# A change to a kernel

A Trainium2 kernel in raw Bass. Each change is traced through the code before it is run; then its result is given, and at the end why.

## The inputs

From the reference program:

~~~python
kernel_name = 'mk_pixart_resid_d4_seqx_r8_13fe7b'
~~~

The reference program's inputs, by name, type and shape:

~~~text
x: float32 [2, 512, 128]
ctx_1024: float32 [2, 77, 128]
condB_tau: float32 [2]
fside_BxS2_0: float32 [2, 77]
condB_pt: float32 [2]
_lenS2: int32 [2]
L0_xcond_Wq: float32 [128, 128]
L0_xcond_bq: float32 [128]
L0_xcond_Wk: float32 [128, 128]
L0_xcond_bk: float32 [128]
L0_xcond_Wv: float32 [128, 128]
L0_xcond_bv: float32 [128]
L0_xcond_Wo: float32 [128, 128]
L0_xcond_bo: float32 [128]
L0_ffn_Wr: float32 [128, 8]
L0_ffn_W1: float32 [8, 128, 512]
L0_ffn_b1: float32 [8, 512]
L0_ffn_W2: float32 [8, 512, 128]
L0_ffn_b2: float32 [8, 128]
L1_xcond_Wq: float32 [128, 128]
L1_xcond_bq: float32 [128]
L1_xcond_Wk: float32 [128, 128]
L1_xcond_bk: float32 [128]
L1_xcond_Wv: float32 [128, 128]
L1_xcond_bv: float32 [128]
L1_xcond_Wo: float32 [128, 128]
L1_xcond_bo: float32 [128]
L1_ffn_router_w: float32 [16, 128]
L1_ffn_gate_up_proj: float32 [16, 128, 256]
L1_ffn_down_proj: float32 [16, 128, 128]
L1_ffn_shared_gate_w: float32 [512, 128]
L1_ffn_shared_up_w: float32 [512, 128]
L1_ffn_shared_down_w: float32 [128, 512]
L2_xcond_W_a: float32 [128, 128]
L2_xcond_W_c: float32 [128, 256]
L2_ffn_sg: float32 [352, 128]
L2_ffn_su: float32 [352, 128]
L2_ffn_sd: float32 [128, 352]
L2_ffn_rg: float32 [7, 352, 128]
L2_ffn_ru: float32 [7, 352, 128]
L2_ffn_rd: float32 [7, 128, 352]
L2_ffn_wr: float32 [7, 128]
L2_ffn_rb: float32 [7]
L3_xcond_Wq: float32 [128, 128]
L3_xcond_bq: float32 [128]
L3_xcond_Wk: float32 [128, 128]
L3_xcond_bk: float32 [128]
L3_xcond_Wv: float32 [128, 128]
L3_xcond_bv: float32 [128]
L3_xcond_Wo: float32 [128, 128]
L3_xcond_bo: float32 [128]
L3_ffn_wqkv: float32 [2, 128, 1536]
L3_ffn_q_scale: float32 [2, 64]
L3_ffn_k_scale: float32 [2, 64]
L3_ffn_wo: float32 [2, 512, 128]
L3_ffn_ln_g: float32 [2, 128]
L3_ffn_ln_b: float32 [2, 128]
L3_ffn_w1: float32 [2, 128, 682]
L3_ffn_b1: float32 [2, 682]
L3_ffn_w2: float32 [2, 341, 128]
L3_ffn_b2: float32 [2, 128]
~~~

## The kernel

This version passes the check below. Parts that the changes do not touch are left out, as marked.

~~~python
from contextlib import ExitStack
import numpy as np
import concourse.bass as bass
from concourse import mybir
F32 = mybir.dt.float32
F32R = mybir.dt.float32r
BF16 = mybir.dt.bfloat16
U32 = mybir.dt.uint32
I32 = mybir.dt.int32
ACT = mybir.ActivationFunctionType
ALU = mybir.AluOpType
AX = mybir.AxisListType
P = 128
B = 2
S = 512
T = B * S
NT = T // P
HT = NT // B
L = 77
EPS = 1e-5
H = 16
DK = P // H
G = 4
HG = H // G
GW = HG * L
NC = -(-H * L // P)
VW = H * (DK + 1)
VG = B * NC // 4
RING = 3
WMAX = 1088
UB = 4
LH = 8
LD = 64
INNER = LH * LD
WIN = 64
QK_SCALE = 8.0
DEPTH = 2
CH3 = 3
L3W = 3 * INNER + 4 * P + 2 * CH3 * P + CH3 * P
C_ID = 0
C_KM = C_ID + P
C_DM = C_KM + HG
C_VM = C_DM + 2
C_IO = C_VM + B * NC * H
C_SH = C_IO + L + 1
C_SE = C_SH + P
C_MS = C_SE + P
NCONST = C_MS + P + WIN
V_BQ = 0
V_BK = V_BQ + 3 * G
V_BV = V_BK + 3 * G
V_B1 = V_BV + 3
V_B2 = V_B1 + 32
V_LG = V_B2 + 8
V_LB = V_LG + DEPTH
# ... lines 56 to 58 left out
V_TAU = V_B23 + DEPTH
V_DEL = V_TAU + B * L
V_PT = V_DEL + B * L
V_RB = V_PT + B
V_QS = V_RB + 8
NVEC = V_QS + DEPTH * 4 * LD
NROW = 3 * P
MOE = ("gelu", "top1", "top2")
def moe_plan():
    plans = []
    first = 0
    for kind, experts, chunks in (("gelu", 8, 4), ("top1", 4 + 16, 1), ("top2", 8, 3)):
        units = [(e, b, c) for e in range(experts) for b in range(B) for c in range(chunks)]
        plans.append(dict(kind=kind, experts=experts, chunks=chunks, first=first, units=units))
        first += experts
    return plans, first
class Count:
    def __init__(self, engine, semaphore):
        self.engine, self.semaphore, self.value = engine, semaphore, 0
    def done(self, instruction):
        self.value += 1
        instruction.then_inc(self.semaphore, 1)
    def wait(self):
        self.engine.wait_ge(self.semaphore, self.value)
def build(nc, d, out, stages):
    plans, n_ring = moe_plan()
    ctx = ExitStack()
    with ctx:
        def sb(name, shape, dt=F32, where=None):
            return (where or ctx).enter_context(nc.sbuf_tensor(name, shape, dt))
        def sem(name):
            return ctx.enter_context(nc.semaphore(name))
        ps = ctx.enter_context(nc.psum_tensor("ps", [P, 8, S], F32))
        bank = [ps[:, i, :] for i in range(8)]
        x = sb("x", [P, NT, P])
        xn = sb("xn", [P, NT, P])
        x_hi = sb("x_hi", [P, T], F32R)
        x_lo = sb("x_lo", [P, T], F32R)
        cst = sb("cst", [P, NCONST])
        vec = sb("vec", [P, NVEC])
# ... lines 99 to 103 left out
        mhalf = sb("mhalf", [P, 16])
# ... lines 105 to 119 left out
        wq_hi = sb("wq_hi", [P, G * 96], F32R, early)
        wq_lo = sb("wq_lo", [P, G * 96], F32R, early)
# ... lines 122 to 143 left out
        att = ExitStack()
        qs = sb("qs", [P, G, T], F32R, att)
# ... lines 146 to 231 left out
        ATT_HEAD = (0, 2, 6)
        MOE_HEAD = (1, 3, 5)
# ... lines 234 to 236 left out
        n_ring = sum(p["experts"] for m, p in enumerate(plans) if ("moe", m) in order)
        WIDTH = (1024, 384, 1088)
        before = {st: 2 * n for n, st in enumerate(order)}
# ... lines 240 to 248 left out
        V_BANK = (0, 1, 2, 3, 7)
        v_stage = [ytmp[:, 0, :], ytmp[:, 1, :], gate[:, 0, :], gate[:, 1, :], gate[:, 2, :]]
        LAG = {"gelu": 2, "top1": 3, "top2": 2, "geglu": 2}
        def half(t, b):
            return t[:, b * S:(b + 1) * S]
        def tiles(b):
            return range(HT * b, HT * (b + 1))
        def first_of_group(kind, e, c):
            return c == 0 and (kind != "top1" or e in (0, 4))
        def last_of_group(kind, chunks, e, c):
            return c == chunks - 1 and (kind != "top1" or e in (3, 19))
        def group_of(kind, e, b):
            if kind == "top1":
                return (0 if e < 4 else 2) + b
            return 2 * e + b
        def rows_of(kind, c):
            return 96 if kind == "top2" and c == 2 else P
        def hid_cols(kind, c, up):
            if kind == "gelu":
                return c * P
            if kind == "top1":
                return up * P
            return up * 352 + c * P
        def out_cols(kind, c):
            return {"gelu": 512, "top1": 256, "top2": 704}[kind] + c * P
        def w3_parts(layer, c0, width):
            if layer == 1 and c0 >= 3 * INNER:
                w = slice(c0 - 3 * INNER, c0 - 3 * INNER + width)
                return w3b_hi[:, w], w3b_lo[:, w]
            return w3_hi[:, c0:c0 + width], w3_lo[:, c0:c0 + width]
        block = ctx.enter_context(nc.Block())
        @block.sync
        def _(sp):
            sp.dma_start(cst[:, :], d["consts"]).then_inc(s["ld_cst"], 16)
            sp.dma_start(x[:, :, :], d["x"]).then_inc(s["ld_x"], 16)
            sp.dma_start(vec[:, :], d["vec"]).then_inc(s["ld_cst"], 16)
            sp.dma_start(ctxT[:, :], d["ctxT"]).then_inc(s["ld_ctx"], 16)
            sp.dma_start(aw[:, 0, :], d["aw"][:, 0, :]).then_inc(s["ld_aw"], 16)
            sp.dma_start(ctx_rep[:, :, :], d["ctx_rep"]).then_inc(s["ld_ctx"], 16)
            sp.dma_start(rows[:, :], d["rows"]).then_inc(s["ld_ctx"], 16)
            sp.dma_start(rw[:, :], d["rw"]).then_inc(s["ld_rw"], 16)
            sp.dma_start(aw[:, 1:3, :], d["aw"][:, 1:3, :]).then_inc(s["ld_aw_more"], 16)
            sp.dma_start(l2w[:, :], d["l2w"]).then_inc(s["ld_l2"], 16)
            sp.dma_start(ctx_n[:, :, :], d["ctx_n"]).then_inc(s["ld_l2"], 16)
            sp.dma_start(slen[:, :], d["slen"]).then_inc(s["ld_l2"], 16)
            for n in range(n_ring):
                if n >= RING:
                    sp.wait_ge(s["wlo_ready"], n - RING + 1)
                m = 0 if n < 8 else 1 if n < 28 else 2
                width = WIDTH[m]
                src = d["w" + str(m)][n - plans[m]["first"]]
                sp.dma_start(w_raw[:, n % RING, 0:width], src).then_inc(s_w[n % RING], 16)
            for layer in range(DEPTH):
                if ("loc", layer) not in order:
                    continue
                if layer == 0:
                    sp.wait_ge(s["wlo_ready"], n_ring)
                    sp.wait_ge(s["out_ps"], sum(n_units))
                else:
                    sp.wait_ge(s["w3lo_ready"], 2)
                sp.dma_start(w3_raw[:, 0:3 * INNER], d["w3"][layer, :, 0:3 * INNER]).then_inc(s["ld_w3"], 16)
                sp.dma_start(w3_raw[:, 3 * INNER:L3W], d["w3"][layer, :, 3 * INNER:L3W]).then_inc(s["ld_w3"], 16)
                if layer == 0:
                    sp.wait_ge(s["x_added"], before[("loc", 0)])
                    sp.dma_start(rope_raw[:, :, :, :], d["rope"]).then_inc(s["ld_rope"], 16)
            for b in range(B):
                sp.wait_ge(s["x_added"], 2 * len(order) - B + b + 1)
                sp.dma_start(out[:, 4 * b:4 * b + 4, :], x[:, 4 * b:4 * b + 4, :]).then_inc(s["stored"], 16)
            sp.wait_ge(s["stored"], 16 * B)
        @block.tensor
        def _(pe):
            def three(dst, a_h, a_l, b_h, b_l, start=True, stop=True):
                pe.matmul(dst, a_h, b_h, start=start, stop=False)
                pe.matmul(dst, a_l, b_h, start=False, stop=False)
                return pe.matmul(dst, a_h, b_l, start=False, stop=stop)
            def turn_x(ln, jx, b):
                pe.wait_ge(s["xn_ready"], 2 * ln + b + 1)
                for k, t in enumerate(tiles(b)):
                    last = pe.transpose(bank[6 + b][:, k * P:(k + 1) * P], xn[:, t, :], ident)
                last.then_inc(s["xT_ps"], 1)
            def head(ln, jx):
                for b in range(B):
                    turn_x(ln, jx, b)
            def attention(i):
                j = ATT_HEAD[i]
                if i == 0:
                    pe.wait_ge(s["ld_cst"], 32)
                    pe.wait_ge(s["ld_ctx"], 48)
                    pe.wait_ge(s["pool_set"], 2)
                else:
                    pe.wait_ge(s["x_added"], before[("att", i)])
                pe.wait_ge(s["ld_aw" if i == 0 else "ld_aw_more"], 16)
                for g in range(G):
                    pe.matmul(bank[4 + g // 3][0:96, (g % 3) * B * L:(g % 3 + 1) * B * L],
                              aw[:, i, 384 + 96 * g:480 + 96 * g], ctxT[:, :], start=True, stop=True)
                pe.matmul(bank[5][0:1, 2 * P:3 * P], vec[:, V_BV + i:V_BV + i + 1], aw[:, i, 896:1024],
                          start=True, stop=True).then_inc(s["k_ps"], 1)
                for vg in range(VG):
                    for q in range(4):
                        c = 4 * vg + q
                        last = pe.matmul(bank[V_BANK[vg]][:, q * P:(q + 1) * P],
                                         ctx_rep[:, c // NC, (c % NC) * P:(c % NC + 1) * P],
                                         aw[:, i, 768:896], start=True, stop=True)
                    last.then_inc(s["v_ps"], 1)
                pe.wait_ge(s["v_taken"], VG * (i + 1))
                head(j, j)
                pe.wait_ge(s["wsplit"], i + 1)
                for b in range(B):
                    pe.wait_ge(s["xlo_ready"], 2 * j + b + 1)
                    for g in range(G):
                        if b == 1:
                            pe.wait_ge(s["q_lo"], 8 * i + g + 1)
                        w = slice(96 * g, 96 * g + 96)
                        three(bank[g][0:96, :], wq_hi[:, w], wq_lo[:, w], half(x_hi, b), half(x_lo, b))\
                            .then_inc(s["q_ps"], 1)
                def scores(t):
                    pe.wait_ge(s["q_lo"], 8 * i + (8 if t >= HT or t == 0 else 4))
                    if t == 0:
                        pe.wait_ge(s["k_ready"], i + 1)
                        pe.wait_ge(s["pool_set"], 3 + i)
                    else:
                        pe.wait_ge(s["sub_done"], NT * i + t)
                    for g in range(G):
                        last = pe.matmul(bank[g][:, 0:GW], qs[:, g, t * P:(t + 1) * P], k_st[:, t // HT, g, :],
                                         start=True, stop=True)
                    last.then_inc(s["score_ps"], 1)
                def turn(t):
                    pe.wait_ge(s["exp_done"], NT * i + t + 1)
                    for k in range(3):
                        n = 3 * (NT * i + t) + k
                        if 3 * t + k >= 2:
                            pe.wait_ge(s["pt_ready"], n - 1)
                        for c in range(4 * k, min(4 * k + 4, NC)):
                            last = pe.transpose(bank[4 + n % 2][:, (c % 4) * P:(c % 4 + 1) * P],
                                                e_sb[:, t % 2, c * P:(c + 1) * P], ident)
                        last.then_inc(s["pt_ps"], 1)
                def values(t):
                    pe.wait_ge(s["pt_ready"], 3 * (NT * i + t) + 3)
                    if t == 0:
                        pe.wait_ge(s["v_ready"], VG * (i + 1))
                    if t > 0:
                        pe.wait_ge(s["on_ready"], NT * i + t)
                    for c in range(NC):
                        last = pe.matmul(bank[7][:, 0:VW], pT[:, t % 2, c * P:(c + 1) * P],
                                         v_bd[:, (t // HT) * NC + c, :, :].rearrange("p h d -> p (h d)"),
                                         start=(c == 0), stop=(c == NC - 1))
                    last.then_inc(s["pv_ps"], 1)
                def turn_out(b):
                    pe.wait_ge(s["on_ready"], NT * i + HT * b + HT)
                    if b == 1:
                        pe.wait_ge(s["x_added"], before[("att", i)] + 1)
                    for k, t in enumerate(tiles(b)):
                        last = pe.transpose(bank[6][:, k * P:(k + 1) * P], on[:, t, :], ident)
                    last.then_inc(s["oT_ps"], 1)
                def project(b):
                    pe.wait_ge(s["oT_lo_ready"], 2 * i + b + 1)
                    pe.wait_ge(s["brow_ready"], i + 1)
                    for k in range(HT):
                        c = slice(k * P, (k + 1) * P)
                        pe.matmul(bank[6][:, c], ones[:, :], brow[:, :], start=True, stop=False)
                        last = three(bank[6][:, c], oT_hi[:, c], oT_lo[:, c], wo_hi[:, :], wo_lo[:, :], start=False)
                    last.then_inc(s["ao_ps"], 1)
                scores(0)
                for t in range(NT):
                    if t + 1 < NT:
                        scores(t + 1)
                    turn(t)
                    values(t)
                    if t == 4:
                        turn_out(0)
                    if t == 5:
                        project(0)
                turn_out(1)
                project(1)
            def feed_forward(kind, m, jx, units, chunks, hid_w, out_w):
                lag, ub, gb = LAG[kind], unit_base[m], group_base[m]
                for n in range(len(units) + lag):
                    if n < len(units):
                        e, b, c = units[n]
# ... lines 428 to 439 left out
                        for up in range(1 if kind == "gelu" else 2):
                            h, lo = hid_w(e, c, up)
                            last = three(bank[2 + 2 * (n % 3) + up][0:r, :], h, lo, half(x_hi, b), half(x_lo, b))
                        last.then_inc(s["hid_ps"], 1)
                    if n == 2 and kind != "geglu":
# ... lines 445 to 478 left out
                def hid_w(e, c, up):
                    slot, c0 = (p["first"] + e) % RING, hid_cols(kind, c, up)
                    w = slice(c0, c0 + rows_of(kind, c))
                    return w_hi[:, slot, w], w_lo[:, slot, w]
                def out_w(e, c, r):
                    slot, c0 = (p["first"] + e) % RING, out_cols(kind, c)
                    return w_hi[0:r, slot, c0:c0 + P], w_lo[0:r, slot, c0:c0 + P]
# ... lines 486 to 526 left out
            def local(layer):
# ... lines 528 to 537 left out
                def proj(t, what):
                    c = slice(t * P, (t + 1) * P)
                    if what == 0:
                        pe.wait_ge(s["xlo_ready"], 2 * ja + (2 if t >= HT or t == 0 else 1))
                        pe.wait_ge(s["w3lo_ready"], 2 * layer + 1)
                        if t > 0:
# ... lines 544 to 553 left out
                def turn_qk(t, what):
                    if what == 0:
                        pe.wait_ge(s["qk_ready"], n0 + t + 1)
                    if 2 * t + what > 0:
                        pe.wait_ge(s["qkT_ready"], 2 * (n0 + t) + what)
                    if what == 0 and t > 2:
                        pe.wait_ge(s["olo_ready"], n0 + t - 2)
                    for c in range(4):
                        last = pe.transpose(bank[5][:, c * P:(c + 1) * P], qk[:, t % 2, what, c * P:(c + 1) * P], ident)
                    last.then_inc(s["qkT_ps"], 1)
# ... lines 564 to 577 left out
                def turn_p(q):
                    t, pair = divmod(q, 4)
                    g = 4 * n0 + q
                    pe.wait_ge(s["p3_ready"], g + 1)
                    if q >= 2:
                        pe.wait_ge(s["pT3_odd" if q % 2 else "pT3_even"], g // 2)
                    for hh in range(2):
                        for blk in range(0 if t % HT else 1, 2):
                            k = 2 * hh + blk
                            last = pe.transpose(bank[2 + q % 2][:, k * P:(k + 1) * P],
                                                p3[:, q % 2, hh, blk * P:(blk + 1) * P], ident)
                    last.then_inc(s["pT3_ps"], 1)
# ... lines 590 to 604 left out
                def turn_o(t):
                    pe.wait_ge(s["on3_ready"], n0 + t + 1)
                    pe.wait_ge(s["qkT_ready"], 2 * (n0 + min(t + 2, NT - 1)) + 2)
                    if t > 0:
                        pe.wait_ge(s["olo_ready"], n0 + t)
                    for c in range(4):
                        last = pe.transpose(bank[5][:, c * P:(c + 1) * P], on3[:, t % 2, c * P:(c + 1) * P], ident)
                    last.then_inc(s["o3_ps"], 1)
                def out3(t):
                    pe.wait_ge(s["olo_ready"], n0 + t + 1)
                    pe.wait_ge(s["w3lo_ready"], 2 * layer + 2)
                    pe.wait_ge(s["kr_ready"], n0 + min(t + 4, NT))
                    if t > 0:
                        pe.wait_ge(s["x3_added"], n0 + t)
                    for c in range(4):
                        cc = slice(c * P, (c + 1) * P)
                        last = three(bank[7][:, 0:P], o_hi[:, t % 2, cc], o_lo[:, t % 2, cc],
                                     *w3_parts(layer, 3 * INNER + c * P, P), start=(c == 0), stop=(c == 3))
                    last.then_inc(s["o3_out"], 1)
                def shift(b):
                    pe.wait_ge(s["x3_added"], n0 + HT * (b + 1))
                    if b == 0:
                        pe.wait_ge(s["v3_ready"], n0 + NT)
                    pe.matmul(bank[6 + b][:, 0:HT * 64], cst[:, C_SH:C_SH + P], x[:, HT * b:HT * b + HT, 64:P],
                              start=True, stop=False)
                    pe.matmul(bank[6 + b][:, 64:HT * 64], cst[:, C_SE:C_SE + P], x[:, HT * b:HT * b + HT - 1, 64:P],
                              start=False, stop=True).then_inc(s["shift_ps"], 1)
                pe.wait_ge(s["pool_set"], 6)
                for what in range(3):
                    proj(0, what)
# ... lines 635 to 669 left out
                def hid_w(e, c, up):
                    return w3_parts(layer, 4 * INNER + ((1 - up) * CH3 + c) * P, P)
                def out_w(e, c, r):
                    return w3_parts(layer, 4 * INNER + (2 * CH3 + c) * P, P)
# ... lines 674 to 679 left out
            for what, i in order:
                {"att": attention, "moe": routed, "l2x": lambda i: l2_attention(), "loc": local}[what](i)
        @block.scalar
        def _(act):
            step = Count(act, s["act_step"])
            def split_w(n):
                m = 0 if n < 8 else 1 if n < 28 else 2
                act.wait_ge(s_w[n % RING], 16 * (n // RING + 1))
                if n >= RING:
                    act.wait_ge(s["out_ps"], units_through[n - RING])
                act.activation(w_hi[:, n % RING, 0:WIDTH[m]], w_raw[:, n % RING, 0:WIDTH[m]], ACT.Copy)\
                    .then_inc(s["whi_ready"], 1)
            def head(jx):
                for b in range(B):
                    act.wait_ge(s["xT_ps"], 2 * jx + b + 1)
                    act.activation(half(x_hi, b), bank[6 + b], ACT.Copy).then_inc(s["xhi_ready"], 1)
            def split_w3(layer, part):
                w = (slice(0, 3 * INNER), slice(3 * INNER, L3W))[part]
                act.wait_ge(s["ld_w3"], 32 * (layer + 1))
                act.activation(w3_parts(layer, w.start, w.stop - w.start)[0], w3_raw[:, w], ACT.Copy)\
                    .then_inc(s["w3hi_ready"], 1)
            def attention(i):
                for vg in range(VG):
                    act.wait_ge(s["v_ps"], VG * i + vg + 1)
                    act.activation(v_stage[vg], bank[V_BANK[vg]], ACT.Copy).then_inc(s["v_taken"], 1)
                head(ATT_HEAD[i])
                for n in range(2 * G):
                    b, g = divmod(n, G)
                    act.wait_ge(s["q_ps"], 8 * i + n + 1)
                    if n == 0:
                        act.wait_ge(s["pool_set"], 3 + i)
                    act.activation(half(qs[0:96, g, :], b), bank[g][0:96, :], ACT.Identity,
                                   bias=vec[0:96, V_BQ + G * i + g:V_BQ + G * i + g + 1]).then_inc(s["q_hi"], 1)
                def out_hi(b):
                    act.wait_ge(s["oT_ps"], 2 * i + b + 1)
                    if b == 1:
                        act.wait_ge(s["ao_ps"], 2 * i + 1)
                    act.activation(oT_hi[:, :], bank[6], ACT.Copy).then_inc(s["oT_hi_ready"], 1)
                for t in range(NT):
                    act.wait_ge(s["sub_done"], NT * i + t + 1)
                    act.activation(e_sb[:, t % 2, 0:H * L], e_sb[:, t % 2, 0:H * L], ACT.Exp).then_inc(s["exp_done"], 1)
                    if t == 5:
                        out_hi(0)
                    if i == 2 and t in (2, 3) and ("loc", 0) in order:
                        split_w3(0, t - 2)
                    if t >= 2:
                        act.wait_ge(s["pv_ps"], NT * i + t - 1)
                    for k in range(3):
                        n = 3 * (NT * i + t) + k
                        w = min(4, NC - 4 * k) * P
                        act.wait_ge(s["pt_ps"], n + 1)
                        act.activation(pT[:, t % 2, 4 * k * P:4 * k * P + w], bank[4 + n % 2][:, 0:w], ACT.Copy)\
                            .then_inc(s["pt_ready"], 1)
                out_hi(1)
            def take_h(layer, b):
                jf = 8 + 2 * layer
                act.wait_ge(s["xT_ps"], 2 * jf + b + 1)
                act.activation(ytmp[:, b, :], bank[6 + b], ACT.Identity, bias=vec[:, V_LB + layer:V_LB + layer + 1],
                               scale=vec[:, V_LG + layer:V_LG + layer + 1]).then_inc(s["hF_ready"], 1)
                act.wait_ge(s["hF_ready"], 2 * layer + b + 1)
                act.activation(half(x_hi, b), ytmp[:, b, :], ACT.Copy).then_inc(s["xhi_ready"], 1)
            def feed_forward(kind, m, units):
                ub, pb = unit_base[m], prod_base[m]
                for n in range(len(units) + 1):
                    if kind == "geglu" and n == 2:
                        take_h(m - 3, 1)
                    if n < len(units):
                        e, b, c = units[n]
                        r = rows_of(kind, c)
                        g = ub + n
                        if kind != "geglu" and b == 0 and c == 0 and plans[m]["first"] + e + 1 < n_ring:
                            split_w(plans[m]["first"] + e + 1)
                        routed_top1 = kind == "top1" and e >= 4
                        if routed_top1:
# ... lines 754 to 778 left out
                    if n == 2 and kind != "geglu":
                        ne = 16 if kind == "top1" else 8
                        for hb in range(B):
                            act.wait_ge(s["cT_ps"], 2 * m + hb + 1)
                            act.activation(half(cT[0:ne, :], hb), bank[hb][0:ne, :], ACT.Copy).then_inc(s["cT_ready"], 1)
                        act.wait_ge(s["cT_ready"], 2 * m + 2)
                        for r in range(4):
                            act.dma_start(crow[32 * r:32 * r + 1, 0:ne // 4, :], cT[r:ne:4, :]).then_inc(s["ld_row"], 16)
            def routed(m):
                head(MOE_HEAD[m])
                act.wait_ge(s["rt_sub"], m + 1)
                if m == 1:
                    act.activation(sm[:, 0, :], m8[:, :, 0], ACT.Exp, scale=-1.0).then_inc(s["rt_exp"], 1)
                else:
                    ne = 8 if m == 0 else 7
                    act.activation(lg[:, :, 0:ne], lg[:, :, 0:ne], ACT.Exp).then_inc(s["rt_exp"], 1)
                feed_forward(plans[m]["kind"], m, plans[m]["units"])
# ... lines 796 to 809 left out
            def local(layer):
# ... lines 811 to 820 left out
                def square(t, what):
                    act.wait_ge(s[("q3_ps", "k3_ps")[what]], n0 + t + 1)
                    if t > 0 and what == 0:
                        act.wait_ge(s["ssq_ready"], n0 + t)
                    act.activation(sq[:, what, :], bank[6 + what], ACT.Square).then_inc(s["sq_ready"], 1)
                def take_v(t):
                    act.wait_ge(s["v3_ps"], n0 + t + 1)
                    act.activation(v_all[:, t, :], bank[6], ACT.Copy).then_inc(s["v3_ready"], 1)
                def take_qk(t, what):
                    act.wait_ge(s["qkT_ps"], 2 * (n0 + t) + what + 1)
                    src = bank[5].rearrange("p (c n) -> p c n", c=4)
                    if what:
                        act.activation(kT[:, :, t * P:(t + 1) * P], src, ACT.Copy).then_inc(s["qkT_ready"], 1)
                        return
                    if t == 0:
                        act.wait_ge(s["pool_set"], 6)
                    act.activation(qT[0:LD, t % 2, 0:LH:2, :], src[0:LD], ACT.Copy)
                    act.activation(qT[LD:P, t % 2, 1:LH:2, :], src[LD:P], ACT.Copy).then_inc(s["qkT_ready"], 1)
# ... lines 839 to 851 left out
                def take_p(q):
                    t = q // 4
                    act.wait_ge(s["pT3_ps"], 4 * n0 + q + 1)
                    if q >= 2:
                        act.wait_ge(s["pv3_ps"], 4 * n0 + q - 1)
                    blk = slice(0 if t % HT else 1, 2)
                    src = bank[3].rearrange("p (h k n) -> p h k n", h=2, k=2)[:, :, blk, :]
                    act.activation(pT3[:, 1, :, :].rearrange("p (h k) n -> p h k n", h=2)[:, :, blk, :], src, ACT.Copy)\
                        .then_inc(s["pT3_odd"], 1)
                def out_hi(t):
                    act.wait_ge(s["o3_ps"], n0 + t + 1)
                    if t >= 2:
                        act.wait_ge(s["o3_out"], n0 + t - 1)
                    act.activation(o_hi[:, t % 2, :], bank[5], ACT.Copy).then_inc(s["ohi_ready"], 1)
# ... lines 866 to 896 left out
                feed_forward("geglu", m, [(0, b, c) for b in range(B) for c in range(CH3)])
            if n_ring:
                split_w(0)
            for what, i in order:
                {"att": attention, "moe": routed, "l2x": lambda i: l2_attention(), "loc": local}[what](i)
                if (what, i) == ("att", 0):
                    act.wait_ge(s["gauss_d2"], 1)
                    act.activation(gauss[:, :, :], gauss[:, :, :], ACT.Exp, scale=-1.0 / 128.0)\
                        .then_inc(s["gauss_ready"], 1)
        @block.gpsimd
        def _(pool):
            step = Count(pool, s["pool_step"])
            def split_w(n):
                m = 0 if n < 8 else 1 if n < 28 else 2
                pool.wait_ge(s["whi_ready"], n + 1)
                w = slice(0, WIDTH[m])
                pool.tensor_tensor(w_lo[:, n % RING, w], w_raw[:, n % RING, w], w_hi[:, n % RING, w].bitcast(F32),
                                   ALU.subtract).then_inc(s["wlo_ready"], 1)
            def norm(ln, halves=range(B)):
                for b in halves:
                    pool.wait_ge(s["ve_ready"], 2 * ln + b + 1)
                    pool.tensor_tensor(rstd[:, HT * b:HT * b + HT], ve[:, HT * b:HT * b + HT], mhalf[:, 0:HT], ALU.pow)\
                        .then_inc(s["rstd_ready"], 1)
            def split_w3(layer, part):
                w = (slice(0, 3 * INNER), slice(3 * INNER, L3W))[part]
                pool.wait_ge(s["w3hi_ready"], 2 * layer + part + 1)
                hi, lo = w3_parts(layer, w.start, w.stop - w.start)
                pool.tensor_tensor(lo, w3_raw[:, w], hi.bitcast(F32), ALU.subtract)\
                    .then_inc(s["w3lo_ready"], 1)
            def attention(i):
                if i > 0:
                    pool.wait_ge(s["x_added"], before[("att", i)])
                step.done(pool.memset(e_sb[:, :, H * L:NC * P], 0.0))
                step.wait()
                pool.memset(qs[96:P, :, :].bitcast(F32), 1.0).then_inc(s["pool_set"], 1)
                pool.wait_ge(s["pool_set"], 3 + i)
                norm(ATT_HEAD[i])
                if i == 0:
                    pool.wait_ge(s["ld_cst"], 32)
                for vg in range(VG):
                    pool.wait_ge(s["v_taken"], VG * i + vg + 1)
                    src = v_stage[vg].rearrange("p (c h d) -> p c h d", c=4, h=H)
                    m = cst[:, C_VM + 4 * vg * H:C_VM + 4 * (vg + 1) * H].rearrange("p (c h) -> p c h", c=4)
                    for q in range(4):
                        last = pool.tensor_tensor(v_bd[:, 4 * vg + q, :, 0:DK], src[:, q, :, :],
                                                  m[:, q, :].unsqueeze(2).to_broadcast([P, H, DK]), ALU.mult)
                    last.then_inc(s["v_ready"], 1)
                if i == 2 and ("loc", 0) in order:
                    split_w3(0, 0)
                    split_w3(0, 1)
            def routed(m):
                p = plans[m]
                kind, gb, cb = p["kind"], group_base[m], cb_base[m]
                norm(MOE_HEAD[m])
                skip = {"gelu": 0, "top1": 4, "top2": 1}[kind]
                def weights_of(e):
# ... lines 953 to 955 left out
                    if w >= 2:
                        if kind == "top1":
                            pool.wait_ge(s["scaled"], 2 * (w - 1))
                        else:
                            pool.wait_ge(s["y_taken"], gb + 2 * (e - 1))
                    pool.wait_ge(s["wlo_ready"], min(p["first"] + max(e - 1, 0) + 2, n_ring))
                    if kind != "top1" and e >= 3:
                        pool.wait_ge(s["acc_added"], 14 * (m // 2) + 2 * (e - 2))
# ... lines 964 to 966 left out
                def add(e, b):
                    pool.wait_ge(s["y_taken"], gb + 2 * e + b + 1)
                    pool.tensor_tensor(half(acc, b), half(acc, b), ytmp[:, b, :], ALU.add).then_inc(s["acc_added"], 1)
                for e in range(p["experts"]):
                    if p["first"] + e + 1 < n_ring:
                        split_w(p["first"] + e + 1)
                    if e == 0 and skip == 0:
                        weights_of(0)
# ... lines 975 to 982 left out
            def local(layer):
                n0 = NT * layer
                if layer == 0:
                    pool.wait_ge(s["x_added"], before[("loc", 0)])
                    norm(7)
                    step.done(pool.memset(p3[:, :, :, 0:WIN], 0.0))
                    step.wait()
                    pool.memset(qT[:, :, :, :], 0.0).then_inc(s["pool_set"], 1)
                for t in range(NT):
                    n = n0 + t
# ... lines 993 to 998 left out
                    step.wait()
                    k = qk[:, t % 2, 1, :].rearrange("p (h d) -> p h d", h=LH)
                    pool.tensor_tensor(k, k, rn[:, t % 2, LH:2 * LH].unsqueeze(2).to_broadcast([P, LH, LD]), ALU.mult)\
                        .then_inc(s["qk_ready"], 1)
                norm(8 + layer, (0,))
                if layer == 0 and ("loc", 1) in order:
                    split_w3(1, 0)
                    split_w3(1, 1)
                norm(8 + layer, (1,))
                if layer == 1:
                    pool.wait_ge(s["xn_ready"], 2 * 9 + 2)
                    pool.wait_ge(s["kept"], 1)
                    pool.tensor_tensor(x[:, :, :], x[:, :, :], kept[:, :, :], ALU.add).then_inc(s["kept_added"], 1)
            pool.memset(mhalf[:, :], -0.5).then_inc(s["pool_set"], 1)
            pool.memset(ones[:, :], 1.0).then_inc(s["pool_set"], 1)
            if n_ring:
                split_w(0)
            for what, i in order:
                {"att": attention, "moe": routed, "l2x": lambda i: norm(L2_HEAD), "loc": local}[what](i)
        @block.vector
        def _(dve):
            step = Count(dve, s["dve_step"])
            def then(instruction):
                step.done(instruction)
                step.wait()
            def split_low(dst, full, upper):
                return dve.tensor_tensor(dst, full, upper.bitcast(F32), ALU.subtract)
            def statistics(b):
                for t in tiles(b):
                    last = dve.bn_stats(stats[:, t, 0:6], x[:, t, :])
                then(last)
            def variance(b, width):
                for t in tiles(b):
                    last = dve.bn_aggr(mv[:, t, :], stats[:, t, 0:width])
                then(last)
                dve.tensor_scalar(ve[:, HT * b:HT * b + HT], mv[:, HT * b:HT * b + HT, 1], EPS, None, ALU.add)\
                    .then_inc(s["ve_ready"], 1)
            def normal(ln, b):
                dve.wait_ge(s["rstd_ready"], 2 * ln + b + 1)
                for t in tiles(b):
                    last = dve.tensor_scalar(xn[:, t, :], x[:, t, :], mv[:, t, 0:1], rstd[:, t:t + 1],
                                             ALU.subtract, ALU.mult)
                last.then_inc(s["xn_ready"], 1)
            def low(jx, b):
                dve.wait_ge(s["xhi_ready"], 2 * jx + b + 1)
                split_low(half(x_lo, b), bank[6 + b], half(x_hi, b)).then_inc(s["xlo_ready"], 1)
            def head(ln, jx):
                for b in range(B):
                    statistics(b)
                    variance(b, 6)
                for b in range(B):
                    normal(ln, b)
                for b in range(B):
                    low(jx, b)
            def shifted_statistics(layer, b):
                dve.wait_ge(s["shift_ps"], 2 * layer + b + 1)
                for k, t in enumerate(tiles(b)):
                    dve.bn_stats(stats[:, t, 0:6], x[:, t, 0:64])
                    last = dve.bn_stats(stats[:, t, 6:12], bank[6 + b][:, 64 * k:64 * k + 64])
                then(last)
                variance(b, 12)
            def shifted_norm(layer, b):
                dve.wait_ge(s["rstd_ready"], 2 * (8 + layer) + b + 1)
                for k, t in enumerate(tiles(b)):
                    dve.tensor_scalar(xn[:, t, 0:64], x[:, t, 0:64], mv[:, t, 0:1], rstd[:, t:t + 1],
                                      ALU.subtract, ALU.mult)
                    last = dve.tensor_scalar(xn[:, t, 64:P], bank[6 + b][:, 64 * k:64 * k + 64], mv[:, t, 0:1],
                                             rstd[:, t:t + 1], ALU.subtract, ALU.mult)
                last.then_inc(s["xn_ready"], 1)
            def shifted_low(layer, b):
                dve.wait_ge(s["xhi_ready"], 2 * (8 + 2 * layer) + b + 1)
                split_low(half(x_lo, b), ytmp[:, b, :], half(x_hi, b)).then_inc(s["xlo_ready"], 1)
            def x_tiles(b):
                return x[:, HT * b:HT * b + HT, :].rearrange("p t d -> p (t d)")
            def attention(i):
                w = aw[:, i, :]
                jh = ATT_HEAD[i]
                def keys_full():
                    dve.wait_ge(s["ld_aw" if i == 0 else "ld_aw_more"], 16)
                    dve.tensor_copy(wq_hi[:, :], w[:, 0:384])
                    then(dve.tensor_copy(wo_hi[:, :], w[:, 896:1024]))
                    split_low(wq_lo[:, :], w[:, 0:384], wq_hi[:, :])
                    split_low(wo_lo[:, :], w[:, 896:1024], wo_hi[:, :]).then_inc(s["wsplit"], 1)
                    dve.wait_ge(s["k_ps"], i + 1)
                    for g in range(G):
# ... lines 1084 to 1088 left out
                def keys_stacked():
                    then(dve.tensor_copy(k_x[:, :, :], k_f[:, :, :]))
                    then(split_low(k_x[32:64, :, :], k_f[32:64, :, :], k_x[32:64, :, :]))
                    for g in range(G):
                        src = k_x[:, g, :].bitcast(F32).rearrange("p (b k) -> p b k", b=B)
                        last = dve.tensor_tensor(
                            k_st[0:96, :, g, :].rearrange("p b (j k) -> p b j k", j=HG),
                            src.unsqueeze(2).to_broadcast([96, B, HG, L]),
                            cst[0:96, C_KM:C_KM + HG].unsqueeze(1).unsqueeze(3).to_broadcast([96, B, HG, L]), ALU.mult)
                    last.then_inc(s["k_ready"], 1)
                    dve.tensor_tensor(brow[:, :], bank[5][0:1, 2 * P:3 * P], rows[0:1, i * P:(i + 1) * P], ALU.add)\
                        .then_inc(s["brow_ready"], 1)
                for b in range(B):
                    statistics(b)
                    variance(b, 6)
                keys_full()
                for b in range(B):
                    normal(jh, b)
                low(jh, 0)
                keys_stacked()
                low(jh, 1)
                for n in range(2 * G):
                    b, g = divmod(n, G)
                    dve.wait_ge(s["q_hi"], 8 * i + n + 1)
                    q = half(qs[64:96, g, :], b)
                    dve.scalar_tensor_tensor(out=q, in0=bank[g][64:96, :], scalar=vec[64:96, V_BQ + G * i + g:V_BQ + G * i + g + 1],
                                             in1=q.bitcast(F32), op0=ALU.add, op1=ALU.subtract).then_inc(s["q_lo"], 1)
                def maximum(t):
                    n = NT * i + t
                    sp_ = ps[:, 0:4, 0:GW].rearrange("p g (j k) -> p g j k", j=HG)
                    m = mx[:, t % 2, :].rearrange("p (g j) -> p g j", g=G)
                    dve.wait_ge(s["score_ps"], n + 1)
                    then(dve.tensor_reduce(m, sp_, AX.X, ALU.max))
                    if t >= 2:
                        dve.wait_ge(s["pt_ps"], 3 * (n - 1))
                    dve.tensor_tensor(e_sb[:, t % 2, 0:H * L].rearrange("p (g j k) -> p g j k", g=G, j=HG), sp_,
                                      m.unsqueeze(3).to_broadcast([P, G, HG, L]), ALU.subtract).then_inc(s["sub_done"], 1)
                def normalise(t):
                    dve.wait_ge(s["pv_ps"], NT * i + t + 1)
                    o = bank[7][:, 0:VW].rearrange("p (h d) -> p h d", h=H)
                    then(dve.reciprocal(rsum[:, t % 2, :], o[:, :, DK]))
                    dve.tensor_tensor(on[:, t, :].rearrange("p (h d) -> p h d", h=H), o[:, :, 0:DK],
                                      rsum[:, t % 2, :].unsqueeze(2).to_broadcast([P, H, DK]), ALU.mult)\
                        .then_inc(s["on_ready"], 1)
                def out_lo(b):
                    dve.wait_ge(s["oT_hi_ready"], 2 * i + b + 1)
                    split_low(oT_lo[:, :], bank[6], oT_hi[:, :]).then_inc(s["oT_lo_ready"], 1)
                def add(b):
                    dve.wait_ge(s["ao_ps"], 2 * i + b + 1)
                    dve.tensor_tensor(x_tiles(b), x_tiles(b), bank[6], ALU.add).then_inc(s["x_added"], 1)
                for t in range(NT):
                    maximum(t)
                    if t >= 1:
                        normalise(t - 1)
                    if t == 5:
                        out_lo(0)
                    if t == 6:
                        add(0)
                normalise(NT - 1)
                out_lo(1)
                add(1)
                dve.wait_ge(s["x_added"], before[("att", i)] + 2)
            def feed_forward(kind, m, units, chunks):
                ub, pb, gb = unit_base[m], prod_base[m], group_base[m]
                lag = LAG[kind]
                def lower(u, full):
                    r = rows_of(kind, units[u][2])
                    k = (ub + u) % UB
                    split_low(a_lo[0:r, k, :], full[0:r, (ub + u) % 3, :], a_hi[0:r, k, :]).then_inc(s["alo_ready"], 1)
                def take_y(e, b):
# ... lines 1159 to 1162 left out
                    if kind == "geglu":
                        v = V_B23 + m - 3
                        i_ = dve.tensor_scalar(half(acc, b), bank[b], vec[:, v:v + 1], None, ALU.add)
                    elif kind == "top1":
                        i_ = dve.tensor_copy(half(acc, b) if e < 4 else ytmp[:, b, :], bank[b])
                    elif w < 0:
                        i_ = dve.tensor_copy(half(acc, b), bank[b])
                    else:
                        dve.wait_ge(s["cb_ready"], cb_base[m] + w + 1)
                        if e >= 2:
                            dve.wait_ge(s["acc_added"], 14 * (m // 2) + 2 * (e - 2) + b + 1)
                        dst = half(acc, b) if e == 0 else ytmp[:, b, :]
                        if kind == "gelu":
                            i_ = dve.scalar_tensor_tensor(out=dst, in0=bank[b], scalar=vec[:, V_B2 + e:V_B2 + e + 1],
                                                          in1=half(cB[:, w % 2, :], b), op0=ALU.add, op1=ALU.mult)
                        else:
                            i_ = dve.tensor_tensor(dst, bank[b], half(cB[:, w % 2, :], b), ALU.mult)
                    i_.then_inc(s["y_taken"], 1)
                for n in range(len(units) + lag + 1):
# ... lines 1182 to 1292 left out
            def l2_attention():
# ... lines 1294 to 1305 left out
                for b in range(B):
# ... lines 1307 to 1312 left out
                    then(dve.tensor_reduce(l2m[:, 0, ts], z, AX.X, ALU.max))
                    dve.tensor_tensor(z, z, every(l2m[:, 0, ts]), ALU.subtract).then_inc(s["s_sub"], 1)
                dve.wait_ge(s["gauss_ready"], 1)
                for b in range(B):
# ... lines 1317 to 1347 left out
                def scale_tables(layer):
                    for k in range(4):
                        v = V_QS + (4 * layer + k) * LD
                        last = dve.tensor_tensor(rope[:, k, :, :], rope_raw[:, k, :, :],
                                                 vec[:, v:v + LD].unsqueeze(1).to_broadcast([P, HT, LD]), ALU.mult)
                    then(last)
# ... lines 1354 to 1364 left out
                def rotate(t, what):
                    dve.wait_ge(s["sq_ready"], 2 * (n0 + t) + what + 1)
                    if what == 0 and t > 0:
                        dve.wait_ge(s["qk_ready"], n0 + t)
                    src = bank[6 + what].rearrange("p (h d) -> p h d", h=LH)
                    swapped = bank[6 + what].rearrange("p (h a d) -> p h a d", h=LH, a=2)[:, :, ::-1, :]
                    c, sn = rope[:, 2 * what, t % HT, :], rope[:, 2 * what + 1, t % HT, :]
                    dve.tensor_tensor(r1[:, what, :].rearrange("p (h d) -> p h d", h=LH), src,
                                      c.unsqueeze(1).to_broadcast([P, LH, LD]), ALU.mult)
                    dve.tensor_tensor(r2[:, what, :].rearrange("p (h a d) -> p h a d", h=LH, a=2), swapped,
                                      sn.rearrange("p (a d) -> p a d", a=2).unsqueeze(1).to_broadcast([P, LH, 2, LD // 2]),
                                      ALU.mult).then_inc(s[("rot_ready", "kr_ready")[what]], 1)
                def norms(t):
                    n = n0 + t
                    dve.wait_ge(s["sq_ready"], 2 * n + 2)
                    if t >= 1:
                        dve.wait_ge(s["qk_ready"], n)
                    then(dve.tensor_reduce(ssq[:, t % 2, :], sq[:, :, :].rearrange("p w (h d) -> p (w h) d", h=LH),
                                           AX.X, ALU.add))
                    dve.tensor_scalar(ssq[:, t % 2, :], ssq[:, t % 2, :], 1e-24, None, ALU.max).then_inc(s["ssq_ready"], 1)
                def query_scale(t):
                    dve.wait_ge(s["qk_ready"], n0 + t + 1)
                    if t >= 2:
                        dve.wait_ge(s["p3_ready"], 4 * (n0 + t) - 4)
                    dve.tensor_scalar(rq[:, t % 2, 0, :], rn[:, t % 2, 0:LH], QK_SCALE, None, ALU.mult)
                    then(dve.tensor_scalar(rq[:, t % 2, 1, :], rn[:, t % 2, 0:LH], -QK_SCALE, None, ALU.mult))
                def maximum(q):
                    t, pair = divmod(q, 4)
                    w = P + (WIN if t % HT else 0)
                    dve.wait_ge(s["sim_ps"], 4 * n0 + q + 1)
                    h = slice(2 * pair, 2 * pair + 2)
                    then(dve.tensor_reduce(mx3[:, t % 2, h],
                                           bank[q % 2][:, 0:384].rearrange("p (h k) -> p h k", h=2)[:, :, 0:w], AX.X, ALU.max))
                    dve.tensor_tensor(nb3[:, t % 2, h], mx3[:, t % 2, h], rq[:, t % 2, 1, h], ALU.mult)\
                        .then_inc(s["nb_ready"], 1)
                def normalise(t):
                    dve.wait_ge(s["pv3_ps"], 4 * (n0 + t) + 4)
                    if t >= 2:
                        dve.wait_ge(s["o3_ps"], n0 + t - 1)
                    then(dve.reciprocal(rs3[:, t % 2, :], sum3[:, t % 2, :]))
                    dve.tensor_tensor(on3[:, t % 2, :].rearrange("p (h d) -> p h d", h=LH),
                                      bank[4].rearrange("p (h d) -> p h d", h=LH),
                                      rs3[:, t % 2, :].unsqueeze(2).to_broadcast([P, LH, LD]), ALU.mult)\
                        .then_inc(s["on3_ready"], 1)
                def out_lo(t):
                    dve.wait_ge(s["ohi_ready"], n0 + t + 1)
                    split_low(o_lo[:, t % 2, :], bank[5], o_hi[:, t % 2, :]).then_inc(s["olo_ready"], 1)
                def add(t):
                    dve.wait_ge(s["o3_out"], n0 + t + 1)
                    dve.tensor_tensor(x[:, t, :], x[:, t, :], bank[7][:, 0:P], ALU.add).then_inc(s["x3_added"], 1)
# ... lines 1415 to 1535 left out
def lay_out(a):
# ... lines 1537 to 1543 left out
    rep[:, :, :H * L] = np.tile(cT, (1, 1, H))
    d["ctx_rep"] = rep
    d["ctx_n"] = c.transpose(1, 0, 2)
    att = ("L0", "L1", "L3")
    aw = np.zeros((P, 3, 1024), f)
    vec = np.zeros((P, NVEC), f)
    rows = np.zeros((1, NROW), f)
    def stack(w):
        return np.repeat(w.reshape(-1, G, 1, 32), 3, axis=2).reshape(-1, G * 96)
# ... lines 1553 to 1623 left out
STAGES = 9
def kernel(**inputs):
    import concourse.bacc as bacc
    from concourse.bass_utils import run_bass_kernel_spmd
    nc = bacc.Bacc("TRN2", target_bir_lowering=False, num_devices=1)
    arrays = {f"in_{k}": v for k, v in lay_out({k: np.asarray(v) for k, v in inputs.items()}).items()}
    d = {k[3:]: nc.dram_tensor(k, v.shape, mybir.dt.from_np(v.dtype), kind="ExternalInput").ap() for k, v in arrays.items()}
    out = nc.dram_tensor("out", (P, NT, P), F32, kind="ExternalOutput").ap()
    build(nc, d, out, STAGES)
    r = run_bass_kernel_spmd(nc, [arrays], core_ids=[0])
    return np.asarray(r.results[0]["out"]).transpose(1, 0, 2).reshape(B, S, P)
~~~

## The check

Each version is built for the chip and then run in the instruction-level simulator with its race detector on. The run must end, and the outputs must be finite and agree with the reference within bounds. A version can fail by a data race, a semaphore race, a deadlock, NaN or inf, wrong values, a read of memory that it has not written, or a refusal by the build. The simulator fills memory that was never written with NaN and refuses most reads of bytes that still belong to an earlier tile.

## Change 1, to the kernel above

~~~diff
--- before.py
+++ after.py
@@ -352,21 +352,22 @@
                     last.then_inc(s["v_ps"], 1)
                 pe.wait_ge(s["v_taken"], VG * (i + 1))
                 head(j, j)
-                pe.wait_ge(s["wsplit"], i + 1)
-                for b in range(B):
+                def queries(b):
+                    pe.wait_ge(s["wsplit"], i + 1)
                     pe.wait_ge(s["xlo_ready"], 2 * j + b + 1)
+                    if b == 1:
+                        pe.wait_ge(s["k_ready"], i + 1)
                     for g in range(G):
-                        if b == 1:
-                            pe.wait_ge(s["q_lo"], 8 * i + g + 1)
                         w = slice(96 * g, 96 * g + 96)
-                        three(bank[g][0:96, :], wq_hi[:, w], wq_lo[:, w], half(x_hi, b), half(x_lo, b))\
+                        three(bank[4 * b + g][0:96, :], wq_hi[:, w], wq_lo[:, w], half(x_hi, b), half(x_lo, b))\
                             .then_inc(s["q_ps"], 1)
                 def scores(t):
-                    pe.wait_ge(s["q_lo"], 8 * i + (8 if t >= HT or t == 0 else 4))
                     if t == 0:
+                        pe.wait_ge(s["q_lo"], 8 * i + 4)
                         pe.wait_ge(s["k_ready"], i + 1)
                         pe.wait_ge(s["pool_set"], 3 + i)
                     else:
+                        pe.wait_ge(s["q_lo"], 8 * i + 8)
                         pe.wait_ge(s["sub_done"], NT * i + t)
                     for g in range(G):
                         last = pe.matmul(bank[g][:, 0:GW], qs[:, g, t * P:(t + 1) * P], k_st[:, t // HT, g, :],
@@ -408,7 +409,9 @@
                         pe.matmul(bank[6][:, c], ones[:, :], brow[:, :], start=True, stop=False)
                         last = three(bank[6][:, c], oT_hi[:, c], oT_lo[:, c], wo_hi[:, :], wo_lo[:, :], start=False)
                     last.then_inc(s["ao_ps"], 1)
+                queries(0)
                 scores(0)
+                queries(1)
                 for t in range(NT):
                     if t + 1 < NT:
                         scores(t + 1)
@@ -708,7 +711,7 @@
                     act.wait_ge(s["q_ps"], 8 * i + n + 1)
                     if n == 0:
                         act.wait_ge(s["pool_set"], 3 + i)
-                    act.activation(half(qs[0:96, g, :], b), bank[g][0:96, :], ACT.Identity,
+                    act.activation(half(qs[0:96, g, :], b), bank[n][0:96, :], ACT.Identity,
                                    bias=vec[0:96, V_BQ + G * i + g:V_BQ + G * i + g + 1]).then_inc(s["q_hi"], 1)
                 def out_hi(b):
                     act.wait_ge(s["oT_ps"], 2 * i + b + 1)
@@ -924,13 +927,13 @@
                 pool.tensor_tensor(lo, w3_raw[:, w], hi.bitcast(F32), ALU.subtract)\
                     .then_inc(s["w3lo_ready"], 1)
             def attention(i):
+                norm(ATT_HEAD[i])
                 if i > 0:
                     pool.wait_ge(s["x_added"], before[("att", i)])
                 step.done(pool.memset(e_sb[:, :, H * L:NC * P], 0.0))
                 step.wait()
                 pool.memset(qs[96:P, :, :].bitcast(F32), 1.0).then_inc(s["pool_set"], 1)
                 pool.wait_ge(s["pool_set"], 3 + i)
-                norm(ATT_HEAD[i])
                 if i == 0:
                     pool.wait_ge(s["ld_cst"], 32)
                 for vg in range(VG):
@@ -1011,10 +1014,11 @@
                     pool.tensor_tensor(x[:, :, :], x[:, :, :], kept[:, :, :], ALU.add).then_inc(s["kept_added"], 1)
             pool.memset(mhalf[:, :], -0.5).then_inc(s["pool_set"], 1)
             pool.memset(ones[:, :], 1.0).then_inc(s["pool_set"], 1)
-            if n_ring:
-                split_w(0)
+            pool.wait_ge(s["pool_set"], 2)
             for what, i in order:
                 {"att": attention, "moe": routed, "l2x": lambda i: norm(L2_HEAD), "loc": local}[what](i)
+                if (what, i) == ("att", 0) and n_ring:
+                    split_w(0)
         @block.vector
         def _(dve):
             step = Count(dve, s["dve_step"])
@@ -1107,12 +1111,14 @@
                 low(jh, 0)
                 keys_stacked()
                 low(jh, 1)
-                for n in range(2 * G):
-                    b, g = divmod(n, G)
-                    dve.wait_ge(s["q_hi"], 8 * i + n + 1)
-                    q = half(qs[64:96, g, :], b)
-                    dve.scalar_tensor_tensor(out=q, in0=bank[g][64:96, :], scalar=vec[64:96, V_BQ + G * i + g:V_BQ + G * i + g + 1],
-                                             in1=q.bitcast(F32), op0=ALU.add, op1=ALU.subtract).then_inc(s["q_lo"], 1)
+                def query_low(b):
+                    for g in range(G):
+                        n = G * b + g
+                        dve.wait_ge(s["q_hi"], 8 * i + n + 1)
+                        q = half(qs[64:96, g, :], b)
+                        dve.scalar_tensor_tensor(out=q, in0=bank[n][64:96, :],
+                                                 scalar=vec[64:96, V_BQ + G * i + g:V_BQ + G * i + g + 1],
+                                                 in1=q.bitcast(F32), op0=ALU.add, op1=ALU.subtract).then_inc(s["q_lo"], 1)
                 def maximum(t):
                     n = NT * i + t
                     sp_ = ps[:, 0:4, 0:GW].rearrange("p g (j k) -> p g j k", j=HG)
@@ -1136,8 +1142,11 @@
                 def add(b):
                     dve.wait_ge(s["ao_ps"], 2 * i + b + 1)
                     dve.tensor_tensor(x_tiles(b), x_tiles(b), bank[6], ALU.add).then_inc(s["x_added"], 1)
+                query_low(0)
                 for t in range(NT):
                     maximum(t)
+                    if t == 0:
+                        query_low(1)
                     if t >= 1:
                         normalise(t - 1)
                     if t == 5:
~~~

### Trace

**Step 1, the diff in order.**
- PE: `queries(b)` replaces the loop. b=0 writes `bank[0..3]`, b=1 writes `bank[4..7]`. The per-g `q_lo` wait goes, and b=1 gains a wait on `k_ready`.
- PE `scores`: t=0 waits for `q_lo` 8i+4, every other t for 8i+8.
- PE issue order: `queries(0)`, `scores(0)`, `queries(1)`, then the tile loop.
- ACT: the `qs` evacuation reads `bank[n]`, n=0..7.
- Pool: `norm(ATT_HEAD[i])` moves ahead of the `x_added` wait and both memsets. A wait `pool_set` >= 2 is added at the start. `split_w(0)` moves to after attention 0.
- DVE: `query_low(b)` reads `bank[4b+g]`; half 0 runs before `maximum(0)`, half 1 after it.

**Step 2, queries(0) on banks 0..3.** The V products used banks 0,1,2,3,7. `pe.wait_ge(s["v_taken"], VG * (i + 1))` still stands before `head`, so ACT has read them. `wsplit` covers `wq_hi` and `wq_lo`, and `xlo_ready` 2j+1 covers both splits of x for half 0. Closed.

**Step 3, queries(1) on banks 4 and 5.** These banks held the key products and the output-row product. `keys_stacked` signals `k_ready` before this instruction: `dve.tensor_tensor(brow[:, :], bank[5][0:1, 2 * P:3 * P], ...)`. Can g=1 of `queries(1)` overwrite bank 5 while `brow` is being read? `k_ready` alone would allow it. But `queries(b)` also waits for `xlo_ready` 2j+2. That comes from `low(jh, 1)`, which DVE issues after `keys_stacked()`. The Trainium skill's PSUM page makes VectorE a strict FIFO queue with increments attached at instruction completion, and the VectorE page has the next op start only after the previous pipe has drained. The increment from `low(jh, 1)` therefore follows the `brow` read. The `k_f` reads of `keys_full` come earlier on the same queue. Closed by the `xlo_ready` wait.

**Step 4, queries(1) on banks 6 and 7.** `turn_x` filled bank 6 for b=0 and bank 7 for b=1. ACT `head` reads both into `x_hi`, and DVE `low` reads both. `low(jh,1)` itself waited for `xhi_ready` 2j+2, and `low(jh,0)` is earlier on DVE. `xlo_ready` 2j+2 thus covers all four reads. The V group in bank 7 was covered by `v_taken`.

**Step 5, scores(0) over banks 0..3.** For i=0, ACT reads banks 0..3 giving `q_hi` 1..4, and DVE waits for `q_hi` n+1 before reading `bank[n][64:96]` and raising `q_lo` to 1..4. PE waits for `q_lo` >= 4, so both readers of each bank are done. ACT and DVE never read one bank together, because DVE follows ACT by `q_hi`. The operands are `qs` columns 0..127: partitions 0..63 by ACT, 64..95 by DVE, 96..127 by the Pool memset, with `pool_set` >= 3+i still awaited. ACT may write columns 512..1023 at that time; those bytes are disjoint. `k_st` is covered by `k_ready`.

**Step 6, middle and last tiles.** `scores(1)` waits for `q_lo` 8i+8 and `sub_done` 8i+1. `scores(4)` reads half 1 of `qs`; all eight low parts were complete by then. `scores(7)` waits for `sub_done` 8i+7. The tile t=1..3 wait is stronger than before, never weaker.

**Step 7, reuse of banks 4..7 by the tile loop.** `turn(0)` writes banks `4 + n % 2` and skips `pt_ready` for its first two groups. Could ACT or DVE still be reading query results there? PE issues `scores(1)` first, whose `q_lo` 8i+8 wait means banks 4..7 have been read by both. `values(0)` on bank 7 and `turn_out(0)` on bank 6 come later still. During `maximum(0)`, DVE reads banks 0..3 while PE writes 4..7: different banks.

**Step 8, a cycle?** PE reaches `queries(1)` needing `low(jh,1)`, which DVE runs before `query_low(0)`. `scores(0)` needs `query_low(0)`, which needs ACT n=0..3, which need `queries(0)`. DVE `maximum(0)` needs `scores(0)`. ACT n=4 needs `q_ps` 8i+5 from `queries(1)`, which needs nothing from `maximum`. DVE then runs `query_low(1)`, releasing `scores(1)`; its other wait, `sub_done`, was raised by `maximum(0)`. ACT reaches `exp` after n=7, before PE asks for `exp_done`. No cycle.

**Step 9, norm before the memsets.** The `pow` reads `mhalf`. It was formerly covered by `pool_set` 3+i; now `pool.wait_ge(s["pool_set"], 2)` makes both opening memsets complete, which also meets the GPSIMD page's warning about cores not being ordered. For i>0, does `norm` overwrite `rstd` while an earlier `normal` reads it? `ve_ready` 2·ln+b+1 is raised by a DVE instruction after those reads. The memsets keep the `x_added` wait. DVE statistics do not depend on the memsets, so the new order adds no cycle. The padding columns of `e_sb` remain covered: `step.wait()` precedes the `qs` memset, whose increment PE awaits in `scores(0)`.

**Step 10, does anyone lean on rstd_ready for the memsets?** ACT waits for `pool_set` 3+i at n=0. DVE writes `qs[64:96]` only after ACT's `q_hi`, and `e_sb` columns 0..H*L, disjoint from the memset columns. Closed.

**Step 11, split_w(0) later on Pool.** SP issues ring loads 0,1,2 and stops at n=3 for `wlo_ready` 1. Every attention 0 input was issued earlier in SP's list. ACT still raises `whi_ready` to 1 at its start. Pool attention 0 waits only for `ve_ready`, `ld_cst` and `v_taken`, none from the ring, so it reaches `split_w(0)`. In `routed`, `split_w(1)` follows, keeping counts 1 then 2. Slot 0 of `w_raw` is rewritten only after that subtract. The definition of `order` is left out; `ATT_HEAD[0]` = 0 and the name `("att", 0)` used by ACT are consistent with it being first.

**Step 12, operands and counts.** Per attention, `q_ps`, `q_hi` and `q_lo` still rise by 8, in the same n order. `bank[n][0:96, :]` is 512 fp32, one bank. `bank[n][64:96]` and `qs[64:96]` start in the same quadrant as before. `start=True` opens each query group, and the later users of banks 4..7 (transposes, `start=(c == 0)`, the ones matmul) begin afresh. No allocation grows.

**Step 13, weighing.** No fault was found. The riskiest new access is `queries(1)` writing bank 5 while `brow` could still be reading it; the `xlo_ready` 2j+2 wait, fed by `low(jh, 1)` behind that read, closes it. What remains is the left-out lines. The forecast is that the version passes.

Verdict before the run: it passes the check (chance of passing: 92 in 100).

### Result

The version passed the check.

## Why change 1 passed

A near version failed with a data race:

~~~text
RaceCondition: Single-core race (core 0)
READ(mhalf) without proper synchronization with prior op WRITE(mhalf) which is Pool instruction #5, but this READ is only synchronized with Pool instructions through #4.
Prior Instruction I-7079 :  PL Memset out=[dt.float32@mhalf_set:[[16, 128], [1, 16]]] mode=Const constant=3204448256  update:S[pool_set]++1
Current Instruction I-7082 :  PL TensorTensor wait:S[ve_ready]>=1 out=[dt.float32@rstd_set:[[8, 128], [1, 4]]] in=[dt.float32@ve_set:[[8, 128], [1, 4]], dt.float32@mhalf_set:[[16, 128], [1, 4]]] op=AluOpType.pow  update:S[rstd_ready]++1
~~~

From that version to this one:

~~~diff
--- before.py
+++ after.py
@@ -1015,4 +1015,5 @@
             pool.memset(mhalf[:, :], -0.5).then_inc(s["pool_set"], 1)
             pool.memset(ones[:, :], 1.0).then_inc(s["pool_set"], 1)
+            pool.wait_ge(s["pool_set"], 2)
             for what, i in order:
                 {"att": attention, "moe": routed, "l2x": lambda i: norm(L2_HEAD), "loc": local}[what](i)
~~~

The easiest break is on Pool. `norm(ATT_HEAD[i])` now runs before the memsets of attention, so the `pow` that reads `mhalf` no longer follows `step.wait()` and `pool.wait_ge(s["pool_set"], 3 + i)`, either of which protected it in the passing kernel. The line that restores the order is `pool.wait_ge(s["pool_set"], 2)`. The two opening memsets are the only increments before it on Pool, so value 2 means both have completed.

The near version differs only by lacking that line. Its message names the pair: Memset I-7079 writes `mhalf`, and TensorTensor I-7082 waits only on `S[ve_ready]>=1` and reads it while synchronised with Pool through #4, not #5. The rule that decides the case: program order on Pool does not order a write before a read, and a completion wait or an explicit drain must do so. The GPSIMD page gives a related warning for bytes written by a different core. The chip's behaviour without the wait is not run.

On PSUM, `queries(1)` could hit bank 5 while `brow` is computed. `pe.wait_ge(s["xlo_ready"], 2 * j + b + 1)` follows `low(jh, 1)`, which DVE issues after that read.

The trace in hindsight. The forecast was right. Step 9 decided it: it tied the moved `pow` to the new wait on `pool_set`.

Step 3 is false in "the next op start only after the previous pipe has drained": the VectorE page says a next op that is not held starts earlier. The strict FIFO queue, with increments at completion, carries the argument.

Step 5 is false in "ACT may write columns 512..1023 at that time": ACT's first write there waits for `q_ps` 8i+5, which `queries(1)` raises behind `scores(0)` on PE, where matmuls complete in program order. The bytes are disjoint in any case, so the conclusion stands.

Step 11 is false in "waits only for `ve_ready`, `ld_cst` and `v_taken`": for i=0 Pool also waits through `step.wait()` and for `pool_set` >= 3. Pool's own memsets meet both, so no cycle follows.

Step 11 also took the place of `("att", 0)` in `order` from left-out lines. The pass settles, for the simulator, the doubts about bank 5, about a cycle, and about the later `split_w(0)`.

To carry over. When a Pool instruction is moved ahead of a semaphore wait, list every operand that wait covered, constants set once by a Pool memset included, and find the completion wait or explicit drain that now orders each write before the read.
